# A change to a kernel

A Trainium2 kernel in Tile for eight cores. Each change is traced through the code before it is run; then its result is given, and at the end why.

## The inputs

From the reference program:

~~~python
kernel_name = 'mk_perceiver_d1_seqx_r4_891283'
~~~

The reference program's inputs, by name, type and shape, before any split over the cores:

~~~text
x: bfloat16 [1, 256, 512]
ctx_2048: bfloat16 [1, 4096, 512]
L0_xattn_wq: bfloat16 [512, 512]
L0_xattn_bq: bfloat16 [512]
L0_xattn_wkv: bfloat16 [1024, 512]
L0_xattn_bkv: bfloat16 [1024]
L0_xattn_wp: bfloat16 [512, 512]
L0_xattn_bp: bfloat16 [512]
L0_attn_weight_qkv: bfloat16 [3072, 512]
L0_attn_weight_proj: bfloat16 [512, 2048]
L0_ffn_w_gate_up: bfloat16 [4096, 512]
L0_ffn_w_down: bfloat16 [512, 2048]
~~~

## The kernel

This version passes the check below.

~~~python
import numpy as np
import ml_dtypes
from concourse import mybir
import concourse.bass as bass
ALL8 = ("core_a", "core_b", "hbm")
BF = mybir.dt.bfloat16
F32 = mybir.dt.float32
ACT = mybir.ActivationFunctionType
ALU = mybir.AluOpType
AX = mybir.AxisListType
GROUPS = [list(range(8))]
MAGIC = 12582912.0
NEG = -3.0e38
def input_shard_spec():
    return {
        "ctx_2048": (None, ALL8, None),
        "L0_xattn_wq": (ALL8, None),
        "L0_xattn_bq": (ALL8,),
        "L0_xattn_wp": (ALL8, None),
        "L0_attn_weight_qkv": (("core_a", "core_b"), None),
        "L0_attn_weight_proj": (None, ALL8),
        "L0_ffn_w_down": (None, ALL8),
    }
def _constants():
    c = np.zeros((128, 576 + 4), np.float32)
    p = np.arange(128)
    c[:, 0:128] = np.eye(128)
    c[p, 128 + p % 16] = 1.0
    c[p, 160 + 16 + p % 16] = 1.0
    c[:, 192:320] = np.where(np.arange(128)[None, :] > p[:, None], NEG, 0.0)
    c[:, 320:448] = 1.0 / 512.0
    c[:, 448:576] = (p[:, None] % 32 == p[None, :] % 32)
    c[p, 576 + p // 32] = 1.0
    return c.astype(ml_dtypes.bfloat16)
def kernel(tc, ins, outs):
    nc = tc.nc
    V, S, G, T, SP = nc.vector, nc.scalar, nc.gpsimd, nc.tensor, nc.sync
    x = ins["x"][0]
    ctx = ins["ctx_2048"][0]
    wq, bq = ins["L0_xattn_wq"], ins["L0_xattn_bq"]
    wkv, bkv = ins["L0_xattn_wkv"], ins["L0_xattn_bkv"]
    wp, bp = ins["L0_xattn_wp"], ins["L0_xattn_bp"]
    wqkv, wproj = ins["L0_attn_weight_qkv"], ins["L0_attn_weight_proj"]
    wgu, wdn = ins["L0_ffn_w_gate_up"], ins["L0_ffn_w_down"]
    out = outs[0][0]
    const_d = nc.inline_tensor(_constants(), name="consts")
    class Pinned:
        def __init__(self, eng):
            self._eng = eng
        def __getattr__(self, name):
            f = getattr(self._eng, name)
            if not callable(f):
                return f
            def call(*a, **k):
                return tc.keep_in_program_order(f(*a, **k))
            return call
    V, S, G, T, SP = Pinned(nc.vector), Pinned(nc.scalar), Pinned(nc.gpsimd), Pinned(nc.tensor), Pinned(nc.sync)
    S.preload_act_table_set("natural_log_exp_and_others")
    with tc.sbuf_pool(name="sb", bufs=1) as sb, tc.sbuf_pool(name="wk", bufs=1) as wk, \
            tc.sbuf_pool(name="pt", bufs=16) as ptp, tc.psum_pool(name="psA", bufs=2) as psA:
        def t(shape, dt, name):
            return sb.tile(shape, dt, name=name)
        idt = t([128, 128], BF, "idt")
        con = t([128, 452], BF, "con")
        ident = idt[:]
        sel0, sel1 = con[:, 0:32], con[:, 32:64]
        cmask, onesm, samer, grp4 = con[:, 64:192], con[:, 192:320], con[:, 320:448], con[:, 448:452]
        xs = t([128, 2, 512], BF, "xs")
        xo = t([32, 512], BF, "xo")
        ctxs = t([128, 4, 512], BF, "ctxs")
        wqp = t([128, 512], BF, "wqp")
        wk0 = t([128, 512], BF, "wk0")
        wkvs = t([128, 512], BF, "wkvs")
        wqkvs = t([128, 4, 512], BF, "wqkvs")
        wprojs = t([128, 4, 256], BF, "wprojs")
        wgus = t([128, 4, 512], BF, "wgus")
        wdns = t([128, 4, 256], BF, "wdns")
        bqs = t([128, 1], BF, "bqs")
        bks = t([128, 4], BF, "bks")
        bvs = t([128, 512], BF, "bvs")
        bps = t([128, 4], BF, "bps")
        eps = t([128, 1], F32, "eps")
        magic = t([128, 1], F32, "magic")
        xv = x.rearrange("(s t a) d -> t s a d", s=8, t=2)
        SP.dma_start(out=xs[:, 0, :], in_=xv[0])
        S.dma_start(out=wqp[0:64, :], in_=wq[:, :])
        G.dma_start(out=wqp[64:128, :], in_=wp[:, :])
        SP.dma_start(out=xs[:, 1, :], in_=xv[1])
        S.dma_start(out=idt[:], in_=const_d[:, 0:128])
        SP.dma_start(out=wk0[:], in_=wkv[0:128, :])
        pid = nc.sync.partition_id()
        half = pid % 2
        SP.dma_start(out=wkvs[:], in_=wkv[bass.ds(pid * 128, 128), :])
        for i in range(2):
            SP.dma_start(out=ctxs[:, 2 * i:2 * i + 2, :], in_=ctx[256 * i:256 * i + 256, :].rearrange("(t p) d -> p t d", p=128))
        for i in range(2):
            G.dma_start(out=bqs[64 * i:64 * i + 64, :], in_=bq.rearrange("(p o) -> p o", o=1))
        G.dma_start(out=bks[:], in_=bkv[0:512].rearrange("(c p) -> p c", p=128))
        V.memset(eps[:], 1e-5)
        V.memset(magic[:], MAGIC)
        wkvT_m = t([128, 4, 128], BF, "wkvT_m")
        wkvT = t([128, 8, 4, 128], BF, "wkvT")
        wk0T = t([128, 4, 128], BF, "wk0T")
        wqT = t([128, 4, 128], BF, "wqT")
        wpT_m = t([128, 4, 64], BF, "wpT_m")
        wpT = t([128, 4, 8, 64], BF, "wpT")
        wpm = t([128, 4, 128], BF, "wpm")
        xqT = t([128, 4, 256], BF, "xqT")
        ctxT = t([128, 4, 512], BF, "ctxT")
        kT = t([128, 4, 512], BF, "kT")
        va = t([128, 4, 16, 33], BF, "va")
        q_mine = t([128, 2, 128], BF, "q_mine")
        q_all = t([128, 8, 2, 128], BF, "q_all")
        send = t([128, 2, 12, 33], BF, "send")
        recv = t([128, 2, 12, 33], BF, "recv")
        sendb = t([128, 2, 4, 33], BF, "sendb")
        recvb = t([128, 2, 4, 33], BF, "recvb")
        xbT = t([128, 5, 32], F32, "xbT")
        xoT = t([128, 4, 32], BF, "xoT")
        wqkvT = t([128, 4, 512], BF, "wqkvT")
        wprojT = t([128, 2, 512], BF, "wprojT")
        wprojm = t([128, 2, 128], BF, "wprojm")
        wguT = t([128, 4, 512], BF, "wguT")
        wdnT = t([128, 2, 512], BF, "wdnT")
        samef = t([128, 128], F32, "samef")
        grpf = t([128, 4], F32, "grpf")
        V.memset(va[:, :, :, 32:33], 1.0)
        def bank(dt=F32):
            return psA.tile([128, 512 if dt == F32 else 1024], dt, name="A")
        cpS = lambda o, i: S.copy(o, i)
        cpV = lambda o, i: V.tensor_copy(o, i)
        def wT_part(dstT, src, nt, k0, kk, copyf, pool=None):
            ps = bank(BF) if pool is None else pool.tile([128, 1024], BF, name="L")
            for k in range(kk):
                for ti in range(nt):
                    T.transpose(ps[:, (k * nt + ti) * 128:(k * nt + ti + 1) * 128],
                                src[:, ti, (k0 + k) * 128:(k0 + k + 1) * 128], ident)
            copyf(dstT[:, k0:k0 + kk, :], ps[:, 0:kk * nt * 128].rearrange("p (k n) -> p k n", k=kk))
        def bcast(i, dst, src, pat):
            inc = cc0.remote_dma_broadcast_einops(dst, src, remote_sem=early[i], repeat=pat)
            cc0.wait_inc(early[i], inc, acquire=[dst])
        def exchange(pairs, **kw):
            with tc.collective(replica_groups=GROUPS, shared_outs=[d for d, _ in pairs], sems=len(pairs)) as cc:
                rss = list(cc.sems)
                for (dst, src), rs in zip(pairs, rss):
                    inc = cc.remote_dma_broadcast_einops(dst, src, remote_sem=rs, **kw)
                    cc.wait_inc(rs, inc, acquire=[dst])
        def k_mm(c):
            ps = bank()
            for k in range(4):
                T.matmul(ps[:], lhsT=wkvT[:, c, k, :], rhs=ctxT[:, k, :], start=k == 0, stop=k == 3)
            return ps
        def k_ev(c, ps):
            V.tensor_scalar(kT[:, c, :], ps[:], bk32[:, c:c + 1], None, ALU.add)
        def k_half(c, i, ps):
            for k in range(4):
                T.matmul(ps[:, i, 0:256], lhsT=wkvT[:, c, k, :], rhs=ctxT[:, k, i * 256:(i + 1) * 256], start=k == 0, stop=k == 3)
        def kh_ev(c, i, ps):
            V.tensor_scalar(kT[:, c, i * 256:(i + 1) * 256], ps[:, i, 0:256], bk32[:, c:c + 1], None, ALU.add)
        def k_chunk(c):
            k_ev(c, k_mm(c))
        sc = 1.0 / np.sqrt(32.0) / 127.0
        st = wk.tile([128, 2, 6], F32, name="st")
        mv = wk.tile([128, 2, 2], F32, name="mv")
        xc = wk.tile([128, 2, 512], F32, name="xc")
        am = wk.tile([128, 2], F32, name="am")
        rstd = wk.tile([128, 2], F32, name="rstd")
        ux = wk.tile([128, 2], F32, name="ux")
        ix = wk.tile([128, 2], F32, name="ix")
        xq = wk.tile([128, 2, 512], BF, name="xq")
        xtmp = wk.tile([128, 2, 512], F32, name="xtmp")
        amw = wk.tile([128, 1], F32, name="amw")
        sw = wk.tile([128, 1], F32, name="sw")
        iw = wk.tile([128, 1], F32, name="iw")
        tmw = wk.tile([128, 512], F32, name="tmw")
        wqq = wk.tile([128, 512], BF, name="wqq")
        bq32 = wk.tile([128, 1], F32, name="bq32")
        bk32 = wk.tile([128, 4], F32, name="bk32")
        early_cm = tc.collective(replica_groups=GROUPS, shared_outs=[wkvT[:], q_all[:], wpT[:]], sems=4)
        cc0 = early_cm.__enter__()
        early = list(cc0.sems)
        with tc.psum_pool(name="psL", bufs=6) as psL:
            def lead(dt=F32):
                return psL.tile([128, 512 if dt == F32 else 1024], dt, name="L")
            def t4(src, pool=None):
                ps = (pool or lead)(BF)
                for k in range(4):
                    T.transpose(ps[:, k * 128:(k + 1) * 128], src[:, k * 128:(k + 1) * 128], ident)
                return ps[:, 0:512].rearrange("p (k n) -> p k n", k=4)
            def rsqrt(i):
                S.activation(rstd[:, i:i + 1], mv[:, i, 1:2], ACT.Ln, bias=eps[:])
                S.activation(rstd[:, i:i + 1], rstd[:, i:i + 1], ACT.Exp, scale=-0.5)
            def ctx_t(i):
                ps = lead(BF)
                for k in range(4):
                    for n in range(2):
                        T.transpose(ps[:, (2 * k + n) * 128:(2 * k + n + 1) * 128], ctxs[:, 2 * i + n, k * 128:(k + 1) * 128], ident)
                return ps
            def ctx_ev(i, ps):
                S.copy(ctxT[:, :, i * 256:(i + 1) * 256], ps[:].rearrange("p (k n) -> p k n", k=4))
            def k0_mm(i):
                ps = lead()
                for k in range(4):
                    T.matmul(ps[:, 0:256], lhsT=wk0T[:, k, :], rhs=ctxT[:, k, i * 256:(i + 1) * 256], start=k == 0, stop=k == 3)
                return ps
            def k0_ev(i, ps):
                V.tensor_scalar(kT[:, 0, i * 256:(i + 1) * 256], ps[:, 0:256], bk32[:, 0:1], None, ALU.add)
            pq = lead()
            def q_mm(i, pq):
                for k in range(4):
                    T.matmul(pq[:, 0:128], lhsT=wqT[:, k, :], rhs=xqT[:, k, i * 128:(i + 1) * 128], start=k == 0, stop=k == 3)
            def q_ev(i, pq):
                V.tensor_scalar(q_mine[:, i, :], pq[:, 0:128], sc, bq32[:], ALU.mult, ALU.add)
                bcast(1 + i, q_all[:, :, i, :], q_mine[:, i, :], "R p f -> S p R f")
            dummy = t([128, 512], BF, "dummy")
            V.memset(dummy[:], 0.0)
            pdum = bank()
            def warm(n, cols=512):
                for _ in range(n):
                    T.matmul(pdum[:, 0:cols], lhsT=dummy[:, 0:128], rhs=dummy[:, 0:cols], start=True, stop=True)
            V.bn_stats(st[:, 0, :], xs[:, 0, :])
            V.bn_aggr(mv[:, 0, :], st[:, 0, :])
            rsqrt(0)
            V.tensor_scalar(xc[:, 0, :], xs[:, 0, :], mv[:, 0, 0:1], None, ALU.subtract)
            V.tensor_reduce(amw[:], wqp[:], AX.X, ALU.max, apply_absolute_value=True)
            V.bn_stats(st[:, 1, :], xs[:, 1, :])
            V.tensor_scalar(sw[:], amw[:], 1.0 / 127.0, 1e-8, ALU.mult, ALU.max)
            V.bn_aggr(mv[:, 1, :], st[:, 1, :])
            V.reciprocal(iw[:], sw[:])
            rsqrt(1)
            V.tensor_reduce(am[:, 0:1], xc[:, 0, :], AX.X, ALU.max, apply_absolute_value=True)
            G.tensor_scalar(tmw[:], wqp[:], iw[:], MAGIC, ALU.mult, ALU.add)
            G.tensor_scalar(wqq[:], tmw[:], -MAGIC, sw[:], ALU.add, ALU.mult)
            G.tensor_scalar(xc[:, 1, :], xs[:, 1, :], -1.0, mv[:, 1, 0:1], ALU.mult, ALU.add)
            V.tensor_scalar(ux[:, 0:1], am[:, 0:1], rstd[:, 0:1], 127e-8, ALU.mult, ALU.max)
            V.tensor_scalar(bq32[:], bqs[:], 1.0 / np.sqrt(32.0), None, ALU.mult)
            V.reciprocal(ix[:, 0:1], ux[:, 0:1])
            V.tensor_scalar(ix[:, 0:1], ix[:, 0:1], rstd[:, 0:1], 127.0, ALU.mult, ALU.mult)
            V.tensor_scalar(xtmp[:, 0, :], xc[:, 0, :], ix[:, 0:1], MAGIC, ALU.mult, ALU.add)
            V.tensor_copy(bk32[:], bks[:])
            V.tensor_scalar(xq[:, 0, :], xtmp[:, 0, :], -MAGIC, ux[:, 0:1], ALU.add, ALU.mult)
            warm(7)
            pw0 = t4(wk0)
            S.copy(wk0T[:], pw0)
            pwm = t4(wkvs)
            S.copy(wkvT_m[:], pwm)
            bcast(0, wkvT[:], wkvT_m[:], "R p k n -> S p R k n")
            warm(1)
            pc0 = ctx_t(0)
            pww = t4(wqq)
            pst = t4(xq[:, 0, :])
            pc1 = ctx_t(1)
            S.copy(wqT[:].rearrange("p k (u n) -> p k u n", u=2),
                   pww[:, :, 0:64].rearrange("p k (u n) -> p k u n", u=1).broadcast_to([128, 4, 2, 64]))
            ctx_ev(0, pc0)
            ctx_ev(1, pc1)
            V.tensor_copy(xqT[:, :, 0:128], pst)
            V.tensor_reduce(am[:, 1:2], xc[:, 1, :], AX.X, ALU.max, apply_absolute_value=True)
            q_mm(0, pq)
            k0a = k0_mm(0)
            k0b = k0_mm(1)
            warm(3, 256)
            q_ev(0, pq)
            V.tensor_scalar(ux[:, 1:2], am[:, 1:2], rstd[:, 1:2], 127e-8, ALU.mult, ALU.max)
            k0_ev(0, k0a)
            V.reciprocal(ix[:, 1:2], ux[:, 1:2])
            V.tensor_scalar(ix[:, 1:2], ix[:, 1:2], rstd[:, 1:2], -127.0, ALU.mult, ALU.mult)
            V.tensor_scalar(xtmp[:, 1, :], xc[:, 1, :], ix[:, 1:2], MAGIC, ALU.mult, ALU.add)
            k0_ev(1, k0b)
            V.memset(bvs[:, 0:1], 0.0)
            SP.dma_start(out=bvs[:], in_=bkv[512:1024].rearrange("(o d) -> o d", o=1).broadcast_to([128, 512]))
            SP.dma_start(out=xo[:], in_=x[bass.ds(pid * 32, 32), :])
            SP.dma_start(out=con[:], in_=const_d[:, 128:580])
            SP.dma_start(out=bps[:], in_=bp.rearrange("(c p) -> p c", p=128))
            V.tensor_scalar(xq[:, 1, :], xtmp[:, 1, :], -MAGIC, ux[:, 1:2], ALU.add, ALU.mult)
            S.copy(wpT_m[:], pww[:, :, 64:128])
        with tc.psum_pool(name="psS", bufs=3) as psS:
            def v_tile(kt):
                ps = bank()
                for k in range(4):
                    T.matmul(ps[:].rearrange("p (r n) -> p r n", r=4), lhsT=ctxT[:, k, kt * 128:(kt + 1) * 128],
                             rhs=wkvT[:, 4:8, k, :], start=k == 0, stop=k == 3)
                V.tensor_tensor(va[:, kt, :, 0:32], ps[:].rearrange("p (h d) -> p h d", d=32),
                                bvs[:].rearrange("p (h d) -> p h d", d=32), ALU.add)
            pts = {}
            def s_exp(c, u):
                tiles = [psS.tile([128, 2, 512], F32, name="s2") for _ in range(2)]
                for kt in range(4 if c < 2 else 2):
                    for j in range(4):
                        key = (kt if c < 2 else 2 * u + kt) * 128
                        n = 128 if c < 2 else 256
                        rhs = q_all[32 * j:32 * j + 32, 2 * c + j // 2, :, :]
                        rhs = rhs[:, u, :] if c < 2 else rhs.rearrange("p t f -> p (t f)")
                        T.matmul(tiles[j // 2][:, j % 2, kt * n:(kt + 1) * n], lhsT=kT[32 * j:32 * j + 32, c, key:key + 128],
                                 rhs=rhs, start=True, stop=True)
                for i in range(2):
                    pt = ptp.tile([128, 2, 512], BF, name="pt")
                    S.activation(pt[:], tiles[i][:], ACT.Exp)
                    pts[c, u, i] = pt
            def p_of(c, j, qt, kt):
                if c < 2:
                    return pts[c, qt, j // 2][:, j % 2, kt * 128:(kt + 1) * 128]
                return pts[c, kt // 2, j // 2][:, j % 2, (kt % 2) * 256 + qt * 128:(kt % 2) * 256 + qt * 128 + 128]
            def av(c, jp):
                ps = bank()
                o = ps[:, 0:132].rearrange("p (t h d) -> p t h d", t=2, h=2)
                for j in (2 * jp, 2 * jp + 1):
                    for qt in range(2):
                        for kt in range(4):
                            T.matmul(o[:, qt, j % 2, :], lhsT=p_of(c, j, qt, kt), rhs=va[:, kt, 4 * c + j, :], start=kt == 0, stop=kt == 3)
                h0 = (0 if c == 3 else 4 * c) + 2 * jp
                V.tensor_copy((sendb if c == 3 else send)[:, :, h0:h0 + 2, :], o)
            s_exp(0, 0)
            k1 = psS.tile([128, 2, 512], F32, name="s2")
            k_half(1, 0, k1)
            pst = t4(xq[:, 1, :], bank)
            k_half(1, 1, k1)
            kh_ev(1, 0, k1)
            V.tensor_copy(xqT[:, :, 128:256], pst)
            pq1 = bank()
            q_mm(1, pq1)
            kh_ev(1, 1, k1)
            q_ev(1, pq1)
            V.memset(wqkvs[:, 0, 0:1], 0.0)
            SP.dma_start(out=wqkvs[:, 0:2, :], in_=wqkv[bass.ds(half * 256, 256), :].rearrange("(t p) d -> p t d", p=128))
            SP.dma_start(out=wqkvs[:, 2:4, :], in_=wqkv[512:768, :].rearrange("(t p) d -> p t d", p=128))
            SP.dma_start(out=wprojs[:], in_=wproj.rearrange("(t p) d -> p t d", p=128))
            SP.dma_start(out=wgus[:, 0:2, :], in_=wgu[bass.ds(pid * 256, 256), :].rearrange("(t p) d -> p t d", p=128))
            SP.dma_start(out=wgus[:, 2:4, :], in_=wgu[bass.ds(pid * 256 + 2048, 256), :].rearrange("(t p) d -> p t d", p=128))
            SP.dma_start(out=wdns[:], in_=wdn.rearrange("(t p) d -> p t d", p=128))
            bcast(3, wpT[:], wpT_m[:], "R p k n -> S p k R n")
            early_cm.__exit__(None, None, None)
            s_exp(1, 0)
            v_tile(0)
            k_chunk(2)
            s_exp(0, 1)
            v_tile(1)
            s_exp(1, 1)
            v_tile(2)
            s_exp(2, 0)
            v_tile(3)
            s_exp(2, 1)
            k_chunk(3)
            V.tensor_copy(samef[:], samer)
            V.tensor_scalar(grpf[:], grp4, 1.0 / 127.0, None, ALU.mult)
            bp32 = wk.tile([128, 4], F32, name="bp32")
            V.tensor_copy(bp32[:], bps[:])
            ps = bank(BF)
            for c in range(4):
                T.transpose(ps[:, c * 32:(c + 1) * 32], xo[:, c * 128:(c + 1) * 128], ident[0:32, 0:32])
            V.tensor_copy(xoT[:], ps[:, 0:128].rearrange("p (c r) -> p c r", c=4))
            V.tensor_tensor(xbT[:, 0:4, :], xoT[:], bp32[:].rearrange("p (c o) -> p c o", o=1).broadcast_to([128, 4, 32]), ALU.add)
            ps = bank()
            for c in range(4):
                T.matmul(ps[:, 0:32], lhsT=onesm, rhs=xoT[:, c, :], start=c == 0, stop=False)
            for c in range(4):
                T.matmul(ps[:, 0:32], lhsT=onesm, rhs=bps[:, c:c + 1].broadcast_to([128, 32]), start=False, stop=c == 3)
            V.tensor_copy(xbT[:, 4, :], ps[:, 0:32])
            wsum = wk.tile([128, 4], F32, name="wsum")
            V.tensor_reduce(wsum[:], wpT[:].rearrange("p k r n -> p k (r n)"), AX.X, ALU.add)
            for k in range(4):
                V.tensor_scalar(wpm[:, k, :], onesm, wsum[:, k:k + 1], None, ALU.mult)
            s_exp(3, 0)
            av(0, 0)
            av(0, 1)
            s_exp(3, 1)
            av(1, 0)
            av(1, 1)
            av(2, 0)
            av(2, 1)
            av(3, 0)
            av(3, 1)
            exchange([(recv[:], send[:]), (recvb[:], sendb[:])], rearrange="R (S a) t h d -> S (R a) t h d")
            wT_part(wqkvT, wqkvs, 4, 0, 2, cpS)
            wT_part(wqkvT, wqkvs, 4, 2, 2, cpS)
        with tc.psum_pool(name="ps2", bufs=1) as ps2, tc.sbuf_pool(name="w2", bufs=1) as w2:
            def pt2(tag, shape, dt=F32):
                return ps2.tile(shape, dt, name=tag)
            def later(dstT, src, nt, k0, copyf):
                wT_part(dstT, src, nt, k0, 2, copyf)
            def warm2(n, cols=128):
                ps = bank()
                for _ in range(n):
                    T.matmul(ps[:, 0:cols], lhsT=dummy[:, 0:128], rhs=dummy[:, 0:cols], start=True, stop=True)
            osum = pt2("b0", [128, 4, 33])
            for g in range(4):
                for qt, sl in enumerate((sel0, sel1)):
                    src = recvb[:, qt, :, :] if g == 3 else recv[:, qt, 4 * g:4 * g + 4, :]
                    T.matmul(osum[32 * g:32 * g + 32, :, :], lhsT=sl, rhs=src, start=qt == 0, stop=qt == 1)
            later(wprojT, wprojs, 4, 0, cpS)
            rl = w2.tile([128, 4], F32, name="rl")
            V.reciprocal(rl[:], osum[:, :, 32])
            on = w2.tile([128, 4, 32], F32, name="on")
            V.tensor_tensor(on[:], osum[:, :, 0:32], rl[:].rearrange("p (h o) -> p h o", o=1).broadcast_to([128, 4, 32]), ALU.mult)
            am1 = w2.tile([128, 1], F32, name="am1")
            V.tensor_reduce(am1[:], on[:], AX.XY, ALU.max, apply_absolute_value=True)
            amg = w2.tile([128, 4], F32, name="amg")
            V.tensor_scalar(amg[:], grpf[:], am1[:], None, ALU.mult)
            pm = pt2("b1", [128, 4])
            T.matmul(pm[:], lhsT=samef[:], rhs=amg[:], start=True, stop=True)
            for h in range(2):
                ps = bank()
                for ti in range(4):
                    T.matmul(ps[:, 0:128], lhsT=wprojs[:, ti, h * 128:(h + 1) * 128], rhs=onesm, start=ti == 0, stop=ti == 3)
                S.copy(wprojm[:, h, :], ps[:, 0:128])
            so = w2.tile([128, 1], F32, name="so")
            io = w2.tile([128, 1], F32, name="io")
            junk = w2.tile([128, 4], F32, name="junk")
            V.tensor_scalar(junk[:], pm[:], 1.0, 1e-8, ALU.mult, ALU.max, accum_out=so[:])
            V.reciprocal(io[:], so[:])
            otmp = w2.tile([128, 128], F32, name="otmp")
            oq = w2.tile([128, 128], BF, name="oq")
            V.tensor_scalar(otmp[:], on[:].rearrange("p h d -> p (h d)"), io[:], MAGIC, ALU.mult, ALU.add)
            V.tensor_scalar(oq[:], otmp[:], -MAGIC, so[:], ALU.add, ALU.mult)
            pT = pt2("b2", [128, 128], BF)
            T.transpose(pT[:], oq[:], ident)
            oqT = w2.tile([128, 4, 32], BF, name="oqT")
            V.tensor_copy(oqT[:].rearrange("p g r -> p (g r)"), pT[:])
            px = pt2("b3", [128, 5, 32])
            for c in range(5):
                for k in range(4):
                    lh = wpm[:, k, :] if c == 4 else wpT[:, k, 2 * c:2 * c + 2, :].rearrange("p r n -> p (r n)")
                    T.matmul(px[:, c, :], lhsT=lh, rhs=oqT[:, k, :], start=k == 0, stop=k == 3)
            x1 = w2.tile([128, 5, 32], F32, name="x1")
            V.tensor_tensor(x1[:], px[:], xbT[:], ALU.add)
            def bc(ap, n):
                return ap.rearrange("p (o r) -> p o r", o=1).broadcast_to([128, n, 32])
            def ln_T(xin, tag, ptag, fill):
                xcc = w2.tile([128, 4, 32], F32, name="xcc" + tag)
                V.tensor_tensor(xcc[:], xin[:, 0:4, :], bc(xin[:, 4, :], 4), ALU.subtract)
                sq = w2.tile([128, 4, 32], BF, name="sq" + tag)
                S.activation(sq[:], xcc[:], ACT.Square)
                fill()
                pv = pt2(ptag, [128, 32])
                for c in range(4):
                    T.matmul(pv[:], lhsT=onesm, rhs=sq[:, c, :], start=c == 0, stop=c == 3)
                rs_ = w2.tile([128, 32], F32, name="rs" + tag)
                S.activation(rs_[:], pv[:], ACT.Ln, bias=eps[:])
                S.activation(rs_[:], rs_[:], ACT.Exp, scale=-0.5)
                xn = w2.tile([128, 4, 32], BF, name="xn" + tag)
                V.tensor_tensor(xn[:], xcc[:], bc(rs_[:], 4), ALU.mult)
                return xn
            xn1 = ln_T(x1, "1", "b4", lambda: warm2(8))
            xa1 = w2.tile([128, 8, 4, 32], BF, name="xa1")
            exchange([(xa1[:], xn1[:])], repeat="R p c r -> S p R c r")
            later(wguT, wgus, 4, 0, cpS)
            later(wguT, wgus, 4, 2, cpV)
            warm2(8)
            xt1 = w2.tile([128, 4, 256], BF, name="xt1")
            qk = w2.tile([128, 3, 256], BF, name="qk")
            vv = w2.tile([128, 2, 128], BF, name="vv")
            s2 = 1.0 / np.sqrt(128.0)
            V.tensor_copy(xt1[:].rearrange("p c (r a) -> p c r a", r=8), xa1[:].rearrange("p r c a -> p c r a"))
            def lin(m, tag):
                ps = pt2(tag, [128, 8, 32])
                for k in range(4):
                    T.matmul(ps[:], lhsT=wqkvT[:, k, m * 128:(m + 1) * 128], rhs=xa1[:, :, k, :], start=k == 0, stop=k == 3)
                if m < 2:
                    V.tensor_scalar(qk[:, m, :], ps[:].rearrange("p r a -> p (r a)"), s2, None, ALU.mult)
                else:
                    S.copy(qk[:, m, :], ps[:].rearrange("p r a -> p (r a)"))
            st_ = []
            def scores(h, tag):
                ps = pt2(tag, [128, 384])
                T.matmul(ps[:, 0:128], lhsT=qk[:, h, 0:128], rhs=qk[:, 2, 0:128], start=True, stop=False)
                T.matmul(ps[:, 0:128], lhsT=ident, rhs=cmask, start=False, stop=True)
                T.matmul(ps[:, 128:384], lhsT=qk[:, h, 128:256], rhs=qk[:, 2, :], start=True, stop=False)
                T.matmul(ps[:, 256:384], lhsT=ident, rhs=cmask, start=False, stop=True)
                st_.append(ps)
            lin(2, "b0")
            lin(0, "b1")
            lin(1, "b2")
            scores(0, "b4")
            psv = pt2("b3", [128, 2, 128])
            for k in range(4):
                T.matmul(psv[:, 0, :], lhsT=xt1[:, k, 0:128], rhs=wqkvT[:, k, 384:512], start=k == 0, stop=k == 3)
            scores(1, "b5")
            for k in range(4):
                T.matmul(psv[:, 1, :], lhsT=xt1[:, k, 128:256], rhs=wqkvT[:, k, 384:512], start=k == 0, stop=k == 3)
            mx = w2.tile([128, 2, 2], F32, name="mx")
            P = w2.tile([128, 2, 384], BF, name="P")
            ll = w2.tile([128, 2, 2], F32, name="ll")
            rl2 = w2.tile([128, 2, 2], F32, name="rl2")
            PT = w2.tile([128, 2, 384], BF, name="PT")
            oT = w2.tile([128, 2, 256], BF, name="oT")
            pieces = ((0, 128), (128, 384))
            for h in range(2):
                for b, (lo, hi) in enumerate(pieces):
                    V.tensor_reduce(mx[:, h, b:b + 1], st_[h][:, lo:hi], AX.X, ALU.max, negate=True)
                for b, (lo, hi) in enumerate(pieces):
                    S.activation(P[:, h, lo:hi], st_[h][:, lo:hi], ACT.Exp, bias=mx[:, h, b:b + 1], accum_out=ll[:, h, b:b + 1])
            V.tensor_copy(vv[:], psv[:])
            ptp_ = []
            for h in range(2):
                V.reciprocal(rl2[:, h, :], ll[:, h, :])
                pPT = pt2("b%d" % h, [128, 384], BF)
                ptp_.append(pPT)
                for b, (lo, hi) in enumerate(pieces):
                    V.tensor_scalar(P[:, h, lo:hi], P[:, h, lo:hi], rl2[:, h, b:b + 1], None, ALU.mult)
            snd2 = w2.tile([128, 8, 5, 32], BF, name="snd2")
            rcv2 = w2.tile([128, 8, 5, 32], BF, name="rcv2")
            def transposes(h):
                for b in range(3):
                    T.transpose(ptp_[h][:, b * 128:(b + 1) * 128], P[:, h, b * 128:(b + 1) * 128], ident)
            def attn_v(h, tag):
                po = pt2(tag, [128, 256])
                T.matmul(po[:], lhsT=vv[:, 0, :], rhs=PT[:, h, 0:256], start=True, stop=False)
                T.matmul(po[:, 128:256], lhsT=vv[:, 1, :], rhs=PT[:, h, 256:384], start=False, stop=True)
                S.copy(oT[:, h, :], po[:])
            transposes(0)
            S.copy(PT[:, 0, :], ptp_[0][:])
            attn_v(0, "b2")
            transposes(1)
            V.tensor_copy(PT[:, 1, :], ptp_[1][:])
            groups = ((0, 1), (2, 3), (4,))
            pj = []
            for i, cs in enumerate(groups):
                pj.append(pt2(("b4", "b5", "b0")[i], [128, len(cs), 256]))
            def proj(i, h):
                for n, c in enumerate(groups[i]):
                    lh = wprojm[:, h, :] if c == 4 else wprojT[:, h, c * 128:(c + 1) * 128]
                    T.matmul(pj[i][:, n, :], lhsT=lh, rhs=oT[:, h, :], start=h == 0 and n == 0,
                             stop=h == 1 and n == len(groups[i]) - 1)
            attn_v(1, "b3")
            for h in range(2):
                for i in range(3):
                    proj(i, h)
            for i, cs in enumerate(groups):
                (V.tensor_copy if i == 1 else S.copy)(
                    snd2[:, :, cs[0]:cs[-1] + 1, :].rearrange("p r c a -> p c r a"),
                    pj[i][:].rearrange("p c (r a) -> p c r a", r=8))
            exchange([(rcv2[:], snd2[:])], rearrange="R p S c r -> S p R c r")
            later(wdnT, wdns, 4, 0, cpV)
            warm2(8)
            py = pt2("b1", [128, 5, 32])
            for r in range(8):
                T.matmul(py[:], lhsT=ident, rhs=rcv2[:, r, :, :], start=r == 0, stop=r == 7)
            x2 = w2.tile([128, 5, 32], F32, name="x2")
            V.tensor_tensor(x2[:], py[:], x1[:], ALU.add)
            xn2 = ln_T(x2, "2", "b2", lambda: warm2(8))
            x2b = w2.tile([128, 4, 32], BF, name="x2b")
            V.tensor_copy(x2b[:], x2[:, 0:4, :])
            S.preload_act_table_set("silu_and_others")
            xa2 = w2.tile([128, 8, 4, 32], BF, name="xa2")
            exchange([(xa2[:], xn2[:])], repeat="R p c r -> S p R c r")
            warm2(16)
            hT = w2.tile([128, 2, 256], BF, name="hT")
            for m in range(2):
                pg = pt2(("b0", "b4")[m], [128, 8, 32])
                pu = pt2(("b3", "b5")[m], [128, 8, 32])
                for dst, off in ((pg, 0), (pu, 256)):
                    for k in range(4):
                        T.matmul(dst[:], lhsT=wguT[:, k, off + m * 128:off + (m + 1) * 128], rhs=xa2[:, :, k, :], start=k == 0, stop=k == 3)
                sg = w2.tile([128, 256], F32, name="sg%d" % m)
                S.activation(sg[:], pg[:].rearrange("p r a -> p (r a)"), ACT.Silu)
                V.tensor_tensor(hT[:, m, :].rearrange("p (t s a) -> p s t a", t=2, s=8),
                                sg[:].rearrange("p (s t a) -> p s t a", s=8, t=2),
                                pu[:].rearrange("p s (t a) -> p s t a", t=2), ALU.mult)
            snd3 = w2.tile([128, 2, 512], BF, name="snd3")
            rcv3 = w2.tile([128, 2, 512], BF, name="rcv3")
            pds = [pt2("b%d" % (1 + tt), [128, 512]) for tt in range(2)]
            for k in range(2):
                for tt in range(2):
                    T.matmul(pds[tt][:], lhsT=hT[:, k, tt * 128:(tt + 1) * 128], rhs=wdnT[:, k, :], start=k == 0, stop=k == 1)
            V.tensor_copy(snd3[:, 0, :], pds[0][:])
            S.copy(snd3[:, 1, :], pds[1][:])
            exchange([(rcv3[:], snd3[:])], rearrange="R (S a) t d -> S (R a) t d")
            pf = [pt2(tag, [32, 256]) for tag in ("b0", "b3")]
            fin = w2.tile([32, 512], BF, name="fin")
            for i in range(2):
                for c in range(2):
                    T.matmul(pf[i][:, c * 128:(c + 1) * 128], lhsT=x2b[:, 2 * i + c, :], rhs=ident, start=c == 0, stop=False)
            warm2(8)
            for i in range(2):
                T.matmul(pf[i][:], lhsT=sel0, rhs=rcv3[:, 0, i * 256:(i + 1) * 256], start=False, stop=False)
                T.matmul(pf[i][:], lhsT=sel1, rhs=rcv3[:, 1, i * 256:(i + 1) * 256], start=False, stop=True)
                (V.tensor_copy if i == 0 else S.copy)(fin[:, i * 256:(i + 1) * 256], pf[i][:])
            fall = w2.tile([32, 8, 512], BF, name="fall")
            exchange([(fall[:], fin[:])], repeat="R p d -> S p R d")
            ov = out.rearrange("(r a) d -> a r d", a=32)
            for q in range(2):
                (nc.sync if q else nc.scalar).dma_start(out=ov[16 * q:16 * q + 16], in_=fall[16 * q:16 * q + 16, :, :])
~~~

## The check

Each version is built for the chip and then run in the instruction-level simulator with its race detector on. The run must end, and the outputs must be finite and agree with the reference within bounds. A version can fail by a data race, a semaphore race, a deadlock, NaN or inf, wrong values, a read of memory that it has not written, or a refusal by the build. The simulator fills memory that was never written with NaN and refuses most reads of bytes that still belong to an earlier tile. Tile gives a tile its slot at its first write; tiles of one tag take their slots in the order in which the code first writes them, while other ready work may be reordered; a deadlock over slots is found when the kernel is built.

## Change 1, to the kernel above

~~~diff
--- before.py
+++ after.py
@@ -11,9 +11,9 @@
 GROUPS = [list(range(8))]
 MAGIC = 12582912.0
 NEG = -3.0e38
+GUARD_COUNT = 512
 def input_shard_spec():
     return {
-        "ctx_2048": (None, ALL8, None),
         "L0_xattn_wq": (ALL8, None),
         "L0_xattn_bq": (ALL8,),
         "L0_xattn_wp": (ALL8, None),
@@ -92,12 +92,15 @@
         half = pid % 2
         SP.dma_start(out=wkvs[:], in_=wkv[bass.ds(pid * 128, 128), :])
         for i in range(2):
-            SP.dma_start(out=ctxs[:, 2 * i:2 * i + 2, :], in_=ctx[256 * i:256 * i + 256, :].rearrange("(t p) d -> p t d", p=128))
+            SP.dma_start(out=ctxs[:, 2 * i:2 * i + 2, :], in_=ctx[bass.ds(pid * 512 + 256 * i, 256), :].rearrange("(t p) d -> p t d", p=128))
         for i in range(2):
             G.dma_start(out=bqs[64 * i:64 * i + 64, :], in_=bq.rearrange("(p o) -> p o", o=1))
         G.dma_start(out=bks[:], in_=bkv[0:512].rearrange("(c p) -> p c", p=128))
         V.memset(eps[:], 1e-5)
         V.memset(magic[:], MAGIC)
+        tiny = t([1, 36], BF, "tiny")
+        V.memset(tiny[:, 0:4], 1e-30)
+        V.memset(tiny[:, 4:36], 1.0)
         wkvT_m = t([128, 4, 128], BF, "wkvT_m")
         wkvT = t([128, 8, 4, 128], BF, "wkvT")
         wk0T = t([128, 4, 128], BF, "wk0T")
@@ -384,48 +387,25 @@
                     T.matmul(ps[:, 0:cols], lhsT=dummy[:, 0:128], rhs=dummy[:, 0:cols], start=True, stop=True)
             osum = pt2("b0", [128, 4, 33])
             for g in range(4):
+                T.matmul(osum[32 * g:32 * g + 32, :, 32], lhsT=tiny[:, 4:36], rhs=tiny[:, 0:4], start=True, stop=False)
+            for g in range(4):
                 for qt, sl in enumerate((sel0, sel1)):
                     src = recvb[:, qt, :, :] if g == 3 else recv[:, qt, 4 * g:4 * g + 4, :]
-                    T.matmul(osum[32 * g:32 * g + 32, :, :], lhsT=sl, rhs=src, start=qt == 0, stop=qt == 1)
+                    T.matmul(osum[32 * g:32 * g + 32, :, :], lhsT=sl, rhs=src, start=False, stop=qt == 1)
             later(wprojT, wprojs, 4, 0, cpS)
             rl = w2.tile([128, 4], F32, name="rl")
             V.reciprocal(rl[:], osum[:, :, 32])
             on = w2.tile([128, 4, 32], F32, name="on")
             V.tensor_tensor(on[:], osum[:, :, 0:32], rl[:].rearrange("p (h o) -> p h o", o=1).broadcast_to([128, 4, 32]), ALU.mult)
-            am1 = w2.tile([128, 1], F32, name="am1")
-            V.tensor_reduce(am1[:], on[:], AX.XY, ALU.max, apply_absolute_value=True)
-            amg = w2.tile([128, 4], F32, name="amg")
-            V.tensor_scalar(amg[:], grpf[:], am1[:], None, ALU.mult)
-            pm = pt2("b1", [128, 4])
-            T.matmul(pm[:], lhsT=samef[:], rhs=amg[:], start=True, stop=True)
-            for h in range(2):
-                ps = bank()
-                for ti in range(4):
-                    T.matmul(ps[:, 0:128], lhsT=wprojs[:, ti, h * 128:(h + 1) * 128], rhs=onesm, start=ti == 0, stop=ti == 3)
-                S.copy(wprojm[:, h, :], ps[:, 0:128])
-            so = w2.tile([128, 1], F32, name="so")
-            io = w2.tile([128, 1], F32, name="io")
-            junk = w2.tile([128, 4], F32, name="junk")
-            V.tensor_scalar(junk[:], pm[:], 1.0, 1e-8, ALU.mult, ALU.max, accum_out=so[:])
-            V.reciprocal(io[:], so[:])
-            otmp = w2.tile([128, 128], F32, name="otmp")
-            oq = w2.tile([128, 128], BF, name="oq")
-            V.tensor_scalar(otmp[:], on[:].rearrange("p h d -> p (h d)"), io[:], MAGIC, ALU.mult, ALU.add)
-            V.tensor_scalar(oq[:], otmp[:], -MAGIC, so[:], ALU.add, ALU.mult)
-            pT = pt2("b2", [128, 128], BF)
-            T.transpose(pT[:], oq[:], ident)
-            oqT = w2.tile([128, 4, 32], BF, name="oqT")
-            V.tensor_copy(oqT[:].rearrange("p g r -> p (g r)"), pT[:])
-            px = pt2("b3", [128, 5, 32])
-            for c in range(5):
-                for k in range(4):
-                    lh = wpm[:, k, :] if c == 4 else wpT[:, k, 2 * c:2 * c + 2, :].rearrange("p r n -> p (r n)")
-                    T.matmul(px[:, c, :], lhsT=lh, rhs=oqT[:, k, :], start=k == 0, stop=k == 3)
-            x1 = w2.tile([128, 5, 32], F32, name="x1")
-            V.tensor_tensor(x1[:], px[:], xbT[:], ALU.add)
+            cnt = w2.tile([1, 1], mybir.dt.int32, name="cnt")
+            okl = w2.tile([128, 2, 4], F32, name="okl")
+            okb = w2.tile([128, 4], BF, name="okb")
+            G.tensor_scalar(okl[:, 0, :], rl[:], 2.0 ** 60, None, ALU.is_le)
+            G.tensor_scalar(okl[:, 1, :], rl[:], 2.0 ** -100, None, ALU.is_ge)
+            G.tensor_tensor(okb[:], okl[:, 0, :], okl[:, 1, :], ALU.mult)
             def bc(ap, n):
                 return ap.rearrange("p (o r) -> p o r", o=1).broadcast_to([128, n, 32])
-            def ln_T(xin, tag, ptag, fill):
+            def ln_T(xin, xn, tag, ptag, fill):
                 xcc = w2.tile([128, 4, 32], F32, name="xcc" + tag)
                 V.tensor_tensor(xcc[:], xin[:, 0:4, :], bc(xin[:, 4, :], 4), ALU.subtract)
                 sq = w2.tile([128, 4, 32], BF, name="sq" + tag)
@@ -437,10 +417,111 @@
                 rs_ = w2.tile([128, 32], F32, name="rs" + tag)
                 S.activation(rs_[:], pv[:], ACT.Ln, bias=eps[:])
                 S.activation(rs_[:], rs_[:], ACT.Exp, scale=-0.5)
-                xn = w2.tile([128, 4, 32], BF, name="xn" + tag)
                 V.tensor_tensor(xn[:], xcc[:], bc(rs_[:], 4), ALU.mult)
-                return xn
-            xn1 = ln_T(x1, "1", "b4", lambda: warm2(8))
+            x1 = w2.tile([128, 5, 32], F32, name="x1")
+            xn1 = w2.tile([128, 4, 32], BF, name="xn1")
+            def out_proj(on, tag, fill1, fill2, fill3):
+                am1 = w2.tile([128, 1], F32, name="am1" + tag)
+                V.tensor_reduce(am1[:], on[:], AX.XY, ALU.max, apply_absolute_value=True)
+                amg = w2.tile([128, 4], F32, name="amg" + tag)
+                V.tensor_scalar(amg[:], grpf[:], am1[:], None, ALU.mult)
+                pm = pt2("b1", [128, 4])
+                T.matmul(pm[:], lhsT=samef[:], rhs=amg[:], start=True, stop=True)
+                fill1()
+                so = w2.tile([128, 1], F32, name="so" + tag)
+                io = w2.tile([128, 1], F32, name="io" + tag)
+                junk = w2.tile([128, 4], F32, name="junk" + tag)
+                V.tensor_scalar(junk[:], pm[:], 1.0, 1e-8, ALU.mult, ALU.max, accum_out=so[:])
+                V.reciprocal(io[:], so[:])
+                otmp = w2.tile([128, 128], F32, name="otmp" + tag)
+                oq = w2.tile([128, 128], BF, name="oq" + tag)
+                V.tensor_scalar(otmp[:], on[:].rearrange("p h d -> p (h d)"), io[:], MAGIC, ALU.mult, ALU.add)
+                V.tensor_scalar(oq[:], otmp[:], -MAGIC, so[:], ALU.add, ALU.mult)
+                pT = pt2("b2", [128, 128], BF)
+                T.transpose(pT[:], oq[:], ident)
+                oqT = w2.tile([128, 4, 32], BF, name="oqT" + tag)
+                V.tensor_copy(oqT[:].rearrange("p g r -> p (g r)"), pT[:])
+                fill2()
+                px = pt2("b3", [128, 5, 32])
+                for c in range(5):
+                    for k in range(4):
+                        lh = wpm[:, k, :] if c == 4 else wpT[:, k, 2 * c:2 * c + 2, :].rearrange("p r n -> p (r n)")
+                        T.matmul(px[:, c, :], lhsT=lh, rhs=oqT[:, k, :], start=k == 0, stop=k == 3)
+                V.tensor_tensor(x1[:], px[:], xbT[:], ALU.add)
+                ln_T(x1, xn1, "1" + tag, "b4", fill3)
+            def nothing():
+                pass
+            def main_fill1():
+                for h in range(2):
+                    ps = bank()
+                    for ti in range(4):
+                        T.matmul(ps[:, 0:128], lhsT=wprojs[:, ti, h * 128:(h + 1) * 128], rhs=onesm, start=ti == 0, stop=ti == 3)
+                    S.copy(wprojm[:, h, :], ps[:, 0:128])
+            def main_fill2():
+                pc = pt2("b5", [1, 4])
+                T.matmul(pc[:], lhsT=va[:, 0, 0, 32:33], rhs=okb[:], start=True, stop=True)
+                V.tensor_reduce(cnt[:], pc[:], AX.X, ALU.add)
+            out_proj(on, "", main_fill1, main_fill2, lambda: warm2(8))
+            cntv = nc.values_load(cnt[0:1, 0:1], min_val=0, max_val=512)
+            with tc.If(cntv < GUARD_COUNT):
+                qf = w2.tile([128, 8, 2, 16], BF, name="qf")
+                SP.dma_start(out=qf[:], in_=q_all[:, :, :, bass.ds(pid * 16, 16)])
+                mrun = w2.tile([128, 4], F32, name="mrun")
+                nm = w2.tile([128, 4], F32, name="nm")
+                mb = w2.tile([128, 4], F32, name="mb")
+                al = w2.tile([128, 4], F32, name="al")
+                lb = w2.tile([128, 4], F32, name="lb")
+                lrun = w2.tile([128, 4], F32, name="lrun")
+                orun = w2.tile([128, 4, 32], F32, name="orun")
+                Pf = w2.tile([128, 4, 512], BF, name="Pf")
+                PTf = w2.tile([128, 4, 4, 128], BF, name="PTf")
+                V.memset(mrun[:], -1e30)
+                V.memset(lrun[:], 0.0)
+                V.memset(orun[:], 0.0)
+                def hb(ap):
+                    return ap.rearrange("p (h o) -> p h o", o=1).broadcast_to([128, 4, 32])
+                with tc.For_i(0, 8, 1) as blk:
+                    SP.dma_start(out=ctxs[:], in_=ctx[bass.ds(blk * 512, 512), :].rearrange("(t p) d -> p t d", p=128))
+                    for k0 in (0, 2):
+                        wT_part(ctxT, ctxs, 4, k0, 2, cpS)
+                    for c in range(4):
+                        k_chunk(c)
+                    for kt in range(4):
+                        v_tile(kt)
+                    sps = []
+                    for j in range(4):
+                        ps = pt2("b%d" % j, [128, 512])
+                        for c in range(4):
+                            T.matmul(ps[32 * c:32 * c + 32, :],
+                                     lhsT=qf[32 * j:32 * j + 32, 2 * c + j // 2, :, :].rearrange("p t a -> p (t a)"),
+                                     rhs=kT[32 * j:32 * j + 32, c, :], start=True, stop=True)
+                        V.tensor_reduce(mb[:, j:j + 1], ps[:], AX.X, ALU.max)
+                        sps.append(ps)
+                    V.tensor_tensor(mb[:], mb[:], mrun[:], ALU.max)
+                    V.tensor_tensor(al[:], mrun[:], mb[:], ALU.subtract)
+                    S.activation(al[:], al[:], ACT.Exp)
+                    V.tensor_scalar(nm[:], mb[:], -1.0, None, ALU.mult)
+                    V.tensor_copy(mrun[:], mb[:])
+                    for j in range(4):
+                        S.activation(Pf[:, j, :], sps[j][:], ACT.Exp, bias=nm[:, j:j + 1], accum_out=lb[:, j:j + 1])
+                    for j in range(4):
+                        ps = bank(BF)
+                        for kt in range(4):
+                            T.transpose(ps[:, kt * 128:(kt + 1) * 128], Pf[:, j, kt * 128:(kt + 1) * 128], ident)
+                        V.tensor_copy(PTf[:, j, :, :], ps[:, 0:512].rearrange("p (k n) -> p k n", k=4))
+                    V.tensor_tensor(lrun[:], lrun[:], al[:], ALU.mult)
+                    V.tensor_tensor(lrun[:], lrun[:], lb[:], ALU.add)
+                    po = pt2("b4", [128, 4, 32])
+                    for c in range(4):
+                        for j in range(4):
+                            for kt in range(4):
+                                T.matmul(po[32 * c:32 * c + 32, j, :], lhsT=PTf[:, j, kt, 32 * c:32 * c + 32],
+                                         rhs=va[:, kt, 4 * c + j, 0:32], start=kt == 0, stop=kt == 3)
+                    V.tensor_tensor(orun[:], orun[:], hb(al[:]), ALU.mult)
+                    V.tensor_tensor(orun[:], orun[:], po[:], ALU.add)
+                V.reciprocal(lrun[:], lrun[:])
+                V.tensor_tensor(orun[:], orun[:], hb(lrun[:]), ALU.mult)
+                out_proj(orun, "f", nothing, nothing, nothing)
             xa1 = w2.tile([128, 8, 4, 32], BF, name="xa1")
             exchange([(xa1[:], xn1[:])], repeat="R p c r -> S p R c r")
             later(wguT, wgus, 4, 0, cpS)
@@ -537,7 +618,8 @@
                 T.matmul(py[:], lhsT=ident, rhs=rcv2[:, r, :, :], start=r == 0, stop=r == 7)
             x2 = w2.tile([128, 5, 32], F32, name="x2")
             V.tensor_tensor(x2[:], py[:], x1[:], ALU.add)
-            xn2 = ln_T(x2, "2", "b2", lambda: warm2(8))
+            xn2 = w2.tile([128, 4, 32], BF, name="xn2")
+            ln_T(x2, xn2, "2", "b2", lambda: warm2(8))
             x2b = w2.tile([128, 4, 32], BF, name="x2b")
             V.tensor_copy(x2b[:], x2[:, 0:4, :])
             S.preload_act_table_set("silu_and_others")
~~~

### Trace

1. The hunks, in order.
 - `GUARD_COUNT = 512` is added, and the `ctx_2048` line leaves the shard spec.
 - The context load now starts at `pid * 512 + 256 * i`.
 - New SBUF tile `tiny` [1, 36] bf16, with two memsets.
 - `osum` (tag b0) gets four K=1 matmuls with `start=True`; the eight old ones become `start=False`.
 - The projection block moves into `out_proj`, with fills. New tiles `cnt`, `okl`, `okb`; `x1` and `xn1` are created outside.
 - `pc` on tag b5, a reduce into `cnt`, `values_load`, then a `tc.If` holding a `For_i` fallback on tags b0 to b4, A and new w2 tiles.
 - `ln_T` takes `xn` as an argument; `xn2` is created by its caller.

2. Context load. Without a spec entry the core sees all of `ctx`. Before, each shard served rows 0 to 511, so eight shards make at least 4096 rows. Core 0, i=0 reads from row 0; core 3, i=1 reads 1792 to 2047; core 7, i=1 reads 3840 to 4095. These are the rows that the shard held, if the shards are laid out in core order. Any order would serve the softmax sum, because keys are summed over all cores. `pid` comes from `nc.sync` and the DMA is on SP. Closed.

3. `tiny`: columns 0:4 are 1e-30 and 4:36 are 1.0, both written by V before use. 1e-30 is a normal bf16 number. The slices have one partition, starting at 0, so K=1, M=32, N=4.

4. `osum` bits. Does the new opening leave stale bits? For g=0 the write to `osum[0:32, :, 32]` with `start=True` clears the bank's bits on quadrant 0, then sets columns 32, 65, 98, 131. The Trainium skill's PSUM page says that a zero region is one bank by the quadrants written, so g=1, 2, 3 clear only their own quadrants.
 Next, sel0 with `start=False` over [32, 4, 33] overwrites where bits are clear and adds at the four denominator columns. sel1 adds everywhere, with `stop` true. The result is the old sum plus 1e-30 in the denominator. All 132 columns are written before `V.reciprocal`. Closed.

5. Could the K=1 matmul and the K=128 one collide as different row tiles in one bank? The four K=1 matmuls all sit on row group 0 and write different column tiles. A K=128 matmul also occupies row group 0 of its column tile, and matmuls complete in program order. The named hazard is two disjoint row tiles of one mode at once, which these are not. Closed.

6. The guard. `rl` is F32 in SBUF. G reads `rl` and writes `okl`, both in SBUF, so the rule against GpSimd on PSUM holds. `okb` is bf16 of 0 or 1, exact. Of `okl`, each Q7 core reads only partitions it wrote itself.
 `pc` is [1, 4]: lhsT `va[:, 0, 0, 32:33]`, memset to 1.0 and never overwritten, since `v_tile` writes only `0:32`. Each sum is at most 128, and the reduce gives at most 512, exact in fp32 and converted to int32 `cnt`. A low-precision accumulation check could bear on an add reduce to int32; it is a 4-byte output and no printed line decides it. This stays as a small risk.

7. Queue order around `pc`. T runs transpose `pT`, then `pc`, then `px`. V runs the `oqT` copy, the `cnt` reduce, then the `x1` add. `okb` needs only `rl`. `pc` waits on G, the reduce waits on `pc`, `px` waits on `oqT`: no cycle. Tag b5 is first written by `pc`, later by `scores(1, "b5")`; `pc` is released after the reduce. `main_fill1` keeps the `wprojm` work in its old place. Closed.

8. Which branch runs? With moderate scores each denominator is near 4096, so `rl` is about 2^-12, between 2^-100 and 2^60. `okb` is 1 in 512 places, `cntv` is 512 and `cntv < 512` is false. The original without a max subtraction gave finite results on these inputs, which bounds the sums above; a sum below 2^-60 would need all scores under about -41. The fallback is built but very probably not run. No collective lies inside the `If`, so cores that differ in branch would still meet at `exchange`.

9. Fallback operands, since the build covers them. `qf` copies `q_all[..., pid*16 : pid*16+16]`. Row order (s t a) puts row 32*pid + 16*t + a at f = 16*pid + a, so (t a) gives 32 rows in the order that sel0 and sel1 give. The step is within the partition, with `pid` on SP. `q_all` was acquired long before.
 The loop reads rows 0–511 at blk=0, 2048–2559 at blk=4, 3584–4095 at blk=7. `wT_part` fills one A bank: 2×4×128 = 1024 bf16, 2 KiB. `k_chunk` and `v_tile` use only `bank()` from psA, still open, and `bk32`, `bvs`, `wkvT`, still live.

10. Score matmuls: lhsT and rhs both start at partition 32j, output at 32c, [32, 512] fp32, one bank. For a given j every write into bank b_j uses row tile j. `po` uses K=128 and outputs at 32c with `start` per 32-column group: a later j clears the bits of the quadrant, but the earlier group is already finished at kt=3, and only bits are cleared. Data survives. Values: partition 32c + row, column j, matching `osum`.

11. Online softmax: `mrun` starts at -1e30, so the first `al` is exp(-1e30) = 0 and the zeroed `lrun`, `orun` stay finite. `lb` comes from `accum_out`, `nm` is -max. `orun` ends scaled by 1/`lrun`. Everything is written before it is read, each loop-carried tile before the loop.

12. Slots. Inside the loop b0 to b3 are held together as `sps`, b4 by `po`, A by two rotating banks; all earlier holders (`osum`, `pm`, `pT`, `px`, `pv`) have had their last reads. `out_proj(orun, "f", ...)` takes b1, b2, b3, b4 in the main order. PSUM stays at 2 + 6 = 8 banks. The w2 growth is mainly `Pf` and `PTf` at 4 KiB each, about 12 KiB in all; resident tiles come to roughly 80 + 15 + 32 KiB plus w2, well under 208 KiB. Names with the suffix "f" are distinct.

13. `x1` and `xn1`: main `out_proj` writes both before the `If`, so a branch not taken leaves them valid for `exchange([(xa1[:], xn1[:])])` and the `x2` add. `xn2` is written in `ln_T` before its exchange.

14. Weighing. No fault follows from the printed lines. What is left is builder behaviour around the int32 reduce and a loop nested in an `If`, between collectives and pinned instructions. The riskiest new access is the `osum` accumulation without `start`, closed by the four `start=True` matmuls that clear each quadrant. Forecast: it passes, taking the main path.

Verdict before the run: it passes the check (chance of passing: 73 in 100).

### Result

The version was refused by the build.

~~~text
ValueError: Not accumulating in float32! This might be a precision bug. Fix or silence `with nc.allow_low_precision(reason=...):`
~~~

## Trying a fix

Step 6 raised this check as a risk and left it open. The refused line is likely `V.tensor_reduce(cnt[:], pc[:], AX.X, ALU.add)`: it is the only add reduce whose output, int32 `cnt`, is not float32. One repair is to sum `pc` into float32, then convert the finished count for `values_load`.

~~~diff
--- before.py
+++ after.py
@@ -461,5 +461,7 @@
                 pc = pt2("b5", [1, 4])
                 T.matmul(pc[:], lhsT=va[:, 0, 0, 32:33], rhs=okb[:], start=True, stop=True)
-                V.tensor_reduce(cnt[:], pc[:], AX.X, ALU.add)
+                cntf = w2.tile([1, 1], F32, name="cntf")
+                V.tensor_reduce(cntf[:], pc[:], AX.X, ALU.add)
+                V.tensor_copy(cnt[:], cntf[:])
             out_proj(on, "", main_fill1, main_fill2, lambda: warm2(8))
             cntv = nc.values_load(cnt[0:1, 0:1], min_val=0, max_val=512)
~~~

The reduce now accumulates in F32, and the copy converts one integer of at most 512, which is exact in both types. `cntf` adds one tiny SBUF tile, and `pc` keeps one reader, so the order on tag b5 stays. The refusal may have hidden a later one, at `values_load`, the loop nested in `tc.If`, or the opening matmuls of `osum`. None follows from the code, so a pass is likelier. Chance of passing: 70 in 100.

The patched version stopped with an error in the simulator.

~~~text
concourse.bass_interp.WorkerFailure: Worker process crashed during simulation: 1 (exit code 1), 2 (exit code 1), 3 (exit code 1), 4 (exit code 1), 5 (exit code 1), 7 (exit code 1), 8 (exit code 1)
Worker 1 raised RuntimeError: I-735: start=False matmul into b0_730 accumulates into some of its elements and overwrites others (their has_written bits differ): an earlier matmul of the group wrote a different footprint
(The other workers' errors are in this exception's `raised`, and on stderr.)
~~~

### A second try, on top of the first

The first fault is gone: the build accepts the F32 reduce, and a fault it hid now shows. Worker 1 refuses I-735, a `start=False` matmul into `b0_730`; the name and order point to `osum`. The opening matmul with `tiny` and `start=True` clears the quadrant's bits and writes columns 32, 65, 98 and 131 alone. The `sel0` matmul, changed from `start=qt == 0` to `start=False`, covers all 132 columns: it would add in 4 and overwrite 128. Step 4 counted on that mixture. The bits must be alike over its whole footprint. Seeding all 132 columns, zero except the four at 1e-30, supplies that and keeps the seed first. The other `start=False` matmuls meet uniform bits.

~~~diff
--- before.py
+++ after.py
@@ -99,7 +99,9 @@
         V.memset(eps[:], 1e-5)
         V.memset(magic[:], MAGIC)
-        tiny = t([1, 36], BF, "tiny")
-        V.memset(tiny[:, 0:4], 1e-30)
-        V.memset(tiny[:, 4:36], 1.0)
+        tiny = t([1, 164], BF, "tiny")
+        tiny_seed = tiny[:, 0:132].rearrange("p (h d) -> p h d", d=33)
+        V.memset(tiny[:, 0:132], 0.0)
+        V.memset(tiny_seed[:, :, 32:33], 1e-30)
+        V.memset(tiny[:, 132:164], 1.0)
         wkvT_m = t([128, 4, 128], BF, "wkvT_m")
         wkvT = t([128, 8, 4, 128], BF, "wkvT")
@@ -388,5 +390,5 @@
             osum = pt2("b0", [128, 4, 33])
             for g in range(4):
-                T.matmul(osum[32 * g:32 * g + 32, :, 32], lhsT=tiny[:, 4:36], rhs=tiny[:, 0:4], start=True, stop=False)
+                T.matmul(osum[32 * g:32 * g + 32, :, :], lhsT=tiny[:, 132:164], rhs=tiny_seed, start=True, stop=False)
             for g in range(4):
                 for qt, sl in enumerate((sel0, sel1)):
~~~

Each opening matmul now sets the bits of all 132 columns in its quadrant, so `sel0` and `sel1` add everywhere. The seed adds zero to the numerators and 1e-30 to the denominators. `tiny` grows to 328 bytes per partition, which fits. Still unproved are the K=1 matmuls beside K=128 ones in one bank, `values_load`, and the join after `tc.If`. These weigh less than the fault removed, so a pass remains the likelier result. Chance of passing: 74 in 100.

The patched version passed the check.

The run confirms that both refusals are gone: the sum is now made in F32 and copied to `cnt`, and the opening covers all of `osum`. The patch cures the fault for the check and gives up nothing of the change, at one more Vector copy, one more memset and wider opening matmuls. The seed could likely instead follow `sel0`, when every bit is set. The fallback's values are not shown by this pass, and the patched version was not run on a chip.

## Why change 1 failed

The rule that decides the refusal is the message's own: a `tensor_reduce` with `ALU.add` has to end in a float32 tile, whatever the size of the count, unless the line is placed under `nc.allow_low_precision(reason=...)`. The Trainium skill's Vector engine page says that the compute is FP32 internally and exact for integers below 2^24, so the count itself loses nothing. Before the change the one add reduce ended in `wsum`, which is F32.

The second fault has a rule of its own. For matmuls called as these are, the simulator wants the `has_written` bits alike over everything that one without `start` writes. By the skill's PSUM page the chip decides column by column, so there the narrow opening would give the intended sum. Before the change each group of `osum` opened and continued on the same [32, 4, 33] footprint.

On a chip. The build refuses this version, so no program exists and nothing reaches a chip.

The trace in hindsight. Step 6 named the check and then let it go: "it is a 4-byte output and no printed line decides it". Width was taken as a possible excuse, yet int32 is not float32, and the printed declaration of `cnt` beside `ALU.add` was enough. Step 14 then counted the matter as "builder behaviour" and forecast a pass.

Step 4 holds in its zero regions and in which bits are set and cleared. It did not ask whether the simulator accepts a group that opens on four columns and continues on 132; the first try's run showed that it does not. Step 14 called this the riskiest access, yet held it closed because each quadrant's bits are cleared. Clearing was not the question: which bits the opening then sets was.

To carry over. When a change adds a `tensor_reduce` with `ALU.add`, read the dtype of the output tile's declaration: an output that is not float32, such as int32, is refused however exact the count is, unless the line is under `nc.allow_low_precision`; the plain repair is to reduce into F32 and copy. When it adds a matmul that opens a group, compare its footprint with that of each later `start=False` matmul: called as the matmuls here are, one that finds some bits set and others clear is refused by the simulator.
